# A change to a kernel

A Trainium2 kernel in raw Bass. Each change is traced through the code before it is run; then its result is given, and at the end why.

## The inputs

From the reference program:

~~~python
kernel_name = 'mk_seq_postln_d2_jaxref_r8_d6b08e'
~~~

The reference program's inputs, by name, type and shape:

~~~text
L0_attn_embedding: float32 [4, 1024, 128]
L0_attn_Wq: float32 [128, 128]
L0_attn_bq: float32 [128]
L0_attn_Wk: float32 [128, 128]
L0_attn_bk: float32 [128]
L0_attn_Wv: float32 [128, 128]
L0_attn_bv: float32 [128]
L0_attn_Wo: float32 [128, 128]
L0_attn_bo: float32 [128]
L0_ffn_wqkv: float32 [2, 128, 1536]
L0_ffn_q_scale: float32 [2, 64]
L0_ffn_k_scale: float32 [2, 64]
L0_ffn_wo: float32 [2, 512, 128]
L0_ffn_ln_g: float32 [2, 128]
L0_ffn_ln_b: float32 [2, 128]
L0_ffn_w1: float32 [2, 128, 682]
L0_ffn_b1: float32 [2, 682]
L0_ffn_w2: float32 [2, 341, 128]
L0_ffn_b2: float32 [2, 128]
L1_attn_ln_w: float32 [128]
L1_attn_ln_b: float32 [128]
L1_attn_w_q: float32 [128, 128]
L1_attn_w_kv: float32 [128, 256]
L1_attn_w_o: float32 [128, 128]
L1_attn_theta: float32 []
L1_ffn_w_gate: int32 [384, 128]
L1_ffn_w_up: int32 [384, 128]
L1_ffn_w_down: int32 [128, 384]
~~~

## The kernel

This version passes the check below. Parts that the changes do not touch are left out, as marked.

~~~python
from contextlib import ExitStack
import numpy as np
import concourse.bass as bass
from concourse import mybir
ACT = mybir.ActivationFunctionType
ALU = mybir.AluOpType
AX = mybir.AxisListType
F32 = mybir.dt.float32
BF16 = mybir.dt.bfloat16
I32 = mybir.dt.int32
P = 128
B = 4
S = 1024
D = 128
T = B * S
TILES = T // P
CH = 512
CT = CH // P
H = 16
HD = D // H
# ... lines 21 to 26 left out
class Step:
    def __init__(self, eng, sem, per, i, passed=None):
        self.eng, self.sem, self.per, self.i, self.n, self.passed = eng, sem, per, i, 0, passed
    def done(self, ins):
        self.n += 1
        ins.then_inc(self.sem, 1)
    def wait(self):
        self.eng.wait_ge(self.sem, self.per * self.i + self.n)
    def then_wait(self, ins):
        self.done(ins)
        self.wait()
    def end(self):
        assert self.n == self.per, (self.n, self.per)
# ... lines 40 to 42 left out
    def sb(self, name, shape, dt=F32):
        return self.ctx.enter_context(self.nc.sbuf_tensor(f"{self.tag}_{name}", shape, dt))
    def ps(self, name, shape, dt=F32):
        return self.ctx.enter_context(self.nc.psum_tensor(f"{self.tag}_{name}", shape, dt))
    def sem(self, name):
        handle = self.nc.alloc_semaphore(name=f"{self.tag}_{name}")
        if not self.handles:
            self.ctx.callback(self.clear)
        self.handles.append(handle)
        return handle
# ... lines 53 to 56 left out
    def sems(self, name, n=2):
        return [self.sem(f"{name}{k}") for k in range(n)]
def row_of(vector):
    return vector.rearrange("(a n) -> a n", a=1).partition_broadcast(P)
def column_of(vector):
    return vector.rearrange("(n a) -> n a", a=1)
def pass_on(eng, passed):
    eng.sem_inc(passed, 1)
def norm_stats(nc, dve, st, stats, mv, veps, x):
    for t in range(CT):
        last = nc.vector.bn_stats(stats[:, t, :], x[:, t, :])
    st.then_wait(last)
    pass_on(dve, st.passed)
    for t in range(CT):
        last = nc.vector.bn_aggr(mv[:, t, :], stats[:, t, :])
    st.then_wait(last)
    return nc.vector.tensor_scalar(veps[:, :], mv[:, :, 1], EPS, None, ALU.add)
# ... lines 74 to 76 left out
        ident = s.sb("ident", [P, P])
        w = {n: s.sb("w" + n, [P, D]) for n in "qkv"}
        bias = {n: s.sb("b" + n, [P, 1]) for n in "qk"}
        bqs = s.sb("bqs", [P, 1])
        bvr = s.sb("bvr", [P, D])
        X = s.sb("X", [P, 2, CT, D])
# ... lines 83 to 86 left out
        pT = [s.ps(f"pT{j}", [P, CH]) for j in range(2)]
        pM = {n: [s.ps(f"p{n}{j}", [P, CH]) for j in range(2)] for n in "qkv"}
        weights_in = s.sem("weights_in")
        zeroed = s.sem("zeroed")
        bias_scaled = s.sem("bias_scaled")
        x_in = s.sems("x_in")
        x_turned = s.sems("x_turned")
        xt_ready = s.sems("xt_ready")
        made = {n: s.sems("made" + n) for n in "qkv"}
        taken = {n: s.sems("taken" + n) for n in "qkv"}
        split = {n: s.sems("split" + n) for n in "qk"}
        stored = {n: s.sems("stored" + n) for n in "qk"}
        dve_step = s.sem("dve_step")
# ... lines 100 to 111 left out
                def load(i, j):
                    sp.wait_ge(x_turned[j], i)
                    sp.dma_start(X[:, j], xr[2 * i + j]).then_inc(x_in[j], 16)
                def store(i, j):
                    for n, dst in (("q", q_parts), ("k", k_parts)):
                        sp.wait_ge(split[n][j], i + 1)
                        sp.dma_start(dst.rearrange("a p t -> p a t")[:, :, bass.ds((2 * i + j) * CH, CH)], PT[n][:, j])\
                            .then_inc(stored[n][j], 16)
# ... lines 120 to 189 left out
def phase_l0_heads(nc, ident_d, q_parts, k_parts, v_all, attn):
    UNITS = 2 * H
    NT = S // P
    HQ = S // 2
    QT = HQ // P
# ... lines 195 to 199 left out
        ident = s.sb("ident", [P, P])
# ... lines 201 to 212 left out
        pT = s.ps("pT", [P, HQ])
# ... lines 214 to 260 left out
                def load(h, j):
                    for band, (a, b) in enumerate(PART_PAIRS):
                        rows = slice(band * HD, band * HD + HD)
                        src = q_parts[a, bass.ds(h * HD, HD), :].rearrange("r (b z t) -> r z b t", z=2, b=B)
                        for z in range(2):
                            sp.dma_start(Q[j][rows, z], src[:, z]).then_inc(loaded[j], 16)
                        sp.dma_start(K[j][rows].rearrange("r b t -> r (b t)"), k_parts[b, bass.ds(h * HD, HD), :])\
                            .then_inc(loaded[j], 16)
# ... lines 269 to 450 left out
        ident = s.sb("ident", [P, P])
        w = s.sb("w", [P, D])
        bias = s.sb("bias", [P, D])
        mhalf = s.sb("mhalf", [P, CT])
        A = s.sb("A", [P, 2, CT, D])
        X = s.sb("X", [P, 2, CT, D])
        AT = s.sb("AT", [P, 2, CH])
        Y = s.sb("Y", [P, 2, CT, D])
        Z = s.sb("Z", [P, 2, CT, D])
        stats = s.sb("stats", [P, CT, 6])
        mv = s.sb("mv", [P, 2, CT, 2])
        veps = s.sb("veps", [P, 2, CT])
        rstd = s.sb("rstd", [P, 2, CT])
        pT = [s.ps(f"pT{j}", [P, CH]) for j in range(2)]
        pY = [s.ps(f"pY{j}", [P, CH]) for j in range(2)]
        weights_in = s.sem("weights_in")
        mhalf_set = s.sem("mhalf_set")
        staged = s.sems("staged")
        x_in = s.sems("x_in")
        turned = s.sems("turned")
        at_ready = s.sems("at_ready")
        made = s.sems("made")
# ... lines 473 to 475 left out
        stored = s.sems("stored")
        dve_step = s.sem("dve_step")
        stats_passed = s.sem("stats_passed")
        TURNS = T // CH // 2
# ... lines 480 to 557 left out
WH = 8
WD = 64
INNER = WH * WD
WINDOW = 64
KEYS = WINDOW + P
PAIRS = WH // 2
HALF = WH // 2
def phase_window_attention(nc, tag, ident_d, x_pad, w_qkv, q_scale, k_scale, w_out, tables_d, mask_d, x_out_d):
    NT = S // P
    with ExitStack() as ctx:
        s = Scope(nc, ctx, tag)
        ident = s.sb("ident", [P, P])
        ident16 = s.sb("ident16", [P, P], BF16)
        mhalf = s.sb("mhalf", [P, 2 * WH])
# ... lines 572 to 577 left out
        Hs = s.sb("H", [P, 2, D])
        X = s.sb("X", [P, 2, D])
        HT = s.sb("HT", [P, 2, P])
# ... lines 581 to 587 left out
        QT = s.sb("QT", [P, 2, PAIRS, P])
        KT = s.sb("KT", [P, 2, PAIRS, KEYS])
# ... lines 590 to 593 left out
        Y = s.sb("Y", [P, 2, D])
# ... lines 595 to 598 left out
        weights_in = s.sem("weights_in")
# ... lines 600 to 602 left out
        h_in, x_in, stored = s.sems("h_in"), s.sems("x_in"), s.sems("stored")
# ... lines 604 to 609 left out
        def reach(eng, sem, count):
            if not (isinstance(count, int) and count <= 0):
                eng.wait_ge(sem, count)
        def steps(eng, step):
            for n in range(-2, 1):
                step(n, n % 2)
            with eng.Fori(0, TILES // 2 - 2) as m:
                for u in range(2):
                    step(2 * m + 1 + u, 1 - u)
            for n in range(TILES - 3, TILES + 1):
                step(n, n % 2)
        def live(n):
            return not isinstance(n, int) or 0 <= n < TILES
        with nc.Block() as block:
# ... lines 624 to 628 left out
                def load_h(n, u):
                    reach(sp, turned, n - 1)
                    for half in range(2):
                        cols = slice(half * D // 2, (half + 1) * D // 2)
                        sp.dma_start(Hs[:, u, cols], x_pad[n // NT, bass.ds(n % NT * P + 1 - half, P), cols]).then_inc(h_in[u], 16)
                def load_x(n, u):
                    reach(sp, y_ready, n - 1)
                    sp.dma_start(X[:, u, :], x_pad[n // NT, bass.ds(n % NT * P + 1, P), :]).then_inc(x_in[u], 16)
# ... lines 637 to 650 left out
            def _(pe):
                pe.wait_ge(weights_in, 16 * 7)
                pe.wait_ge(cleared, 4)
                def step(n, u):
# ... lines 655 to 725 left out
            def _(act):
                def step(n, u):
# ... lines 728 to 758 left out
                    if live(n - 1):
                        reach(act, y_ready, n)
                        act.dma_start(x_out_d[(n - 1) // NT, bass.ds((n - 1) % NT * P, P), :], Y[:, 1 - u, :]).then_inc(stored[1 - u], 16)
                    if live(n + 1):
# ... lines 763 to 766 left out
                        for r in range(2):
                            rows = slice(WD * r, WD * r + WD)
# ... lines 769 to 772 left out
                        nc.scalar.copy(V[:, 1 - u, :], pV[:, :]).then_inc(v_ready, 1)
                steps(act, step)
            @block.gpsimd
            def _(pool):
                nc.gpsimd.memset(E[:, :, 0:WINDOW], 0.0).then_inc(cleared, 1)
                nc.gpsimd.memset(KT[:, 0, :, 0:WINDOW], 0.0).then_inc(cleared, 1)
                nc.gpsimd.memset(V[:, 1, :], 0.0).then_inc(cleared, 1)
                nc.gpsimd.memset(QT[:, :, :, :], 0.0).then_inc(cleared, 1)
                nc.gpsimd.memset(mhalf[:, :], -0.5).then_inc(mhalf_set, 1)
                pool.wait_ge(mhalf_set, 1)
                def step(n, u):
                    if not live(n + 2):
                        return
                    k = n + 2
                    pool.wait_ge(spun, k + 1)
                    c = C[:, u, :, :]
                    nc.gpsimd.tensor_tensor(c, c, N[:, :, :], ALU.add).then_inc(added, 1)
                    pool.wait_ge(squares_ready, k + 1)
                    reach(pool, rotated, k)
                    nc.gpsimd.tensor_tensor(inv[:, :], ss[:, :], mhalf[:, :], ALU.pow).then_inc(inv_ready, 1)
                    pool.wait_ge(inv_ready, k + 1)
                    pool.wait_ge(added, k + 1)
                    kk = C[:, u, 1, :].rearrange("p (h d) -> p h d", h=WH)
                    nc.gpsimd.tensor_tensor(kk, kk, inv[:, WH:2 * WH].rearrange("p (h a) -> p h a", a=1).broadcast_to([P, WH, WD]),
                                            ALU.mult).then_inc(rotated, 1)
                    reach(pool, exped[1], k - 1)
                    nc.gpsimd.tensor_tensor(inv_q[:, u, :], ss[:, 0:WH], mhalf[:, 0:WH], ALU.pow).then_inc(inv_q_ready, 1)
                steps(pool, step)
            @block.vector
            def _(dve):
                dve.wait_ge(weights_in, 16 * 7)
                half_d = WD // 2
                for z in range(2):
                    cos, sin = tab[:, 2 * z, :, :], tab[:, 2 * z + 1, :, :]
                    g = scales[:, z, :].rearrange("p (a d) -> p a d", a=1)
                    nc.vector.tensor_tensor(cos, cos, g.broadcast_to([P, NT, WD]), ALU.mult).then_inc(tab_ready, 1)
# ... lines 809 to 813 left out
                nc.vector.tensor_copy(ident16[:, :], ident[:, :]).then_inc(tab_ready, 1)
                dve.wait_ge(tab_ready, 8)
                def step(n, u):
# ... lines 817 to 829 left out
                    if live(n - 1):
# ... lines 831 to 833 left out
                        nc.vector.tensor_tensor(Y[:, 1 - u, :], pO[:, 0:D], X[:, 1 - u, :], ALU.add).then_inc(y_ready, 1)
# ... lines 835 to 844 left out
                    if live(n + 2):
# ... lines 846 to 849 left out
                        for z in range(2):
                            src = pQK[:, z, :].rearrange("p (h d) -> p h d", h=WH)
# ... lines 852 to 855 left out
                            nc.vector.tensor_tensor(cos, src, tc.broadcast_to([P, WH, WD]), ALU.mult)
                            for f in range(2):
                                mine, other = slice(f * half_d, (f + 1) * half_d), slice((1 - f) * half_d, (2 - f) * half_d)
                                last = nc.vector.tensor_tensor(sin[:, :, mine], src[:, :, other], ts[:, :, mine].broadcast_to([P, WH, half_d]),
                                                               ALU.mult)
                        last.then_inc(spun, 1)
                    if live(n + 2):
                        reach(dve, inv_q_ready, k)
                        nc.vector.tensor_reduce(ss[:, :], SQ[:, :, :].rearrange("p z (h d) -> p (z h) d", h=WH), AX.X, ALU.add).then_inc(summed, 1)
                        dve.wait_ge(summed, k + 1)
                        nc.vector.tensor_scalar(ss[:, :], ss[:, :], 1e-24, None, ALU.max).then_inc(squares_ready, 1)
                    if live(n + 1):
                        dve.wait_ge(qk_turned, n + 2)
                        reach(dve, scored[1], n + 1)
                        k = pQK[:, 1, :].rearrange("p (a t) -> p a t", a=PAIRS)
                        nc.vector.tensor_copy(KT[:, 1 - u, :, WINDOW:KEYS], k)
                        if not live(n):
# ... lines 873 to 883 stand in the diff
        mhalf = s.sb("mhalf", [P, CT])
        wg = s.sb("wg", [P, hidden])
        wu = s.sb("wu", [P, hidden])
        wd = s.sb("wd", [P, KT, D])
        Hs = s.sb("H", [P, 2, CT, D])
        X = [s.sb(f"X{r}", [P, 2, CT, D]) for r in range(NR)]
        HT = s.sb("HT", [P, 2, CH])
        G = [s.sb(f"G{k}", [P, CH]) for k in range(KT)]
        U = [s.sb(f"U{k}", [P, 2, CH]) for k in range(KT)]
        Y = s.sb("Y", [P, 2, CT, D])
        Z = s.sb("Z", [P, 2, CT, D])
        stats = s.sb("stats", [P, CT, 6])
        mv = s.sb("mv", [P, 2, 2, CT, 2])
        veps = s.sb("veps", [P, 2, 2, CT])
        rstd = s.sb("rstd", [P, 2, 2, CT])
        pT = s.ps("pT", [P, CH])
# ... lines 900 to 1145 stand in the diff
def phase_l1_attention(nc, tag, ident_d, x_d, ln_w, ln_b, w_q, w_kv, w_o, theta, rope_d, mask1_d, mask2_d, x_out_d):
    NT = S // P
    QUARTER = HD // 2
    with ExitStack() as ctx:
        s = Scope(nc, ctx, tag)
        ident = s.sb("ident", [P, P])
        mhalf = s.sb("mhalf", [P, CT])
        wqkv = s.sb("wqkv", [P, 3 * D])
        wo = s.sb("wo", [P, D])
        gain, bias = s.sb("gain", [P, 1]), s.sb("bias", [P, 1])
        mask1 = s.sb("mask1", [P, H // 2, 2 * HW])
        mask2 = s.sb("mask2", [P, VW])
        th = s.sb("th", [P, 8])
        pos = s.sb("pos", [P, NT])
# ... lines 1160 to 1163 left out
        X = s.sb("X", [P, 2, CT, D])
        R = s.sb("R", [P, 2, CT, D])
        N = s.sb("N", [P, 2, CT, D])
        HT = s.sb("HT", [P, 2, CH])
# ... lines 1168 to 1177 left out
        QT = s.sb("QT", [P, 2, CH])
# ... lines 1179 to 1183 left out
        Y = s.sb("Y", [P, 2, CT, D])
        Z = s.sb("Z", [P, 2, CT, D])
        stats = s.sb("stats", [P, CT, 6])
        mv = s.sb("mv", [P, 2, 2, CT, 2])
        veps = s.sb("veps", [P, 2, 2, CT])
        rstd = s.sb("rstd", [P, 2, 2, CT])
        pT = s.ps("pT", [P, CH])
# ... lines 1191 to 1195 left out
        weights_in = s.sem("weights_in")
# ... lines 1197 to 1199 left out
        x_in, r_in, stored, done = s.sems("x_in"), s.sems("r_in"), s.sems("stored"), s.sems("done")
        var_in, rstd_in, var_out, rstd_out = s.sem("var_in"), s.sem("rstd_in"), s.sem("var_out"), s.sem("rstd_out")
        h_normed, turned, ht_ready = s.sem("h_normed"), s.sem("turned"), s.sem("ht_ready")
        made, v_taken, rotated, kk_ready, qq_ready = (s.sem(n) for n in ("made", "v_taken", "rotated", "kk_ready", "qq_ready"))
# ... lines 1204 to 1208 left out
        a_turned, at_ready, y_made, y_taken = s.sem("a_turned"), s.sem("at_ready"), s.sem("y_made"), s.sem("y_taken")
        dve_step = s.sem("dve_step")
        stats_passed = s.sem("stats_passed")
        in_step, rec_ready = s.sem("in_step"), s.sem("rec_ready")
        setup_step = s.sem("setup_step")
        WEIGHTS = 16 * 11
        with nc.Block() as block:
            def reach(eng, sem, count):
                if not (isinstance(count, int) and count <= 0):
                    eng.wait_ge(sem, count)
# ... lines 1219 to 1224 left out
            def _(sp):
                for dst, src in ((ident[:, :], ident_d), (wqkv[:, 0:D], w_q), (wqkv[:, D:3 * D], w_kv), (wo[:, :], w_o),
# ... lines 1227 to 1229 left out
                    sp.dma_start(dst, src).then_inc(weights_in, 16)
                rows = lambda x: x.rearrange("b (j t p) d -> b j p t d", t=CT, p=P)
                def load_x(i):
                    for j in range(2):
                        reach(sp, h_normed, 2 * i)
                        sp.dma_start(X[:, j], rows(x_d)[i, j]).then_inc(x_in[j], 16)
                def body(i, more):
                    if more:
                        load_x(i + 1)
                    for j in range(2):
                        reach(sp, y_taken, 2 * i)
                        sp.dma_start(R[:, j], rows(x_d)[i, j]).then_inc(r_in[j], 16)
                    for j in range(2):
                        sp.wait_ge(done[j], i + 1)
                        sp.dma_start(rows(x_out_d)[i, j], Z[:, j]).then_inc(stored[j], 16)
                sequences(sp, lambda: load_x(0), body)
                for j in range(2):
                    sp.wait_ge(stored[j], 16 * B)
            @block.gpsimd
            def _(pool):
                nc.gpsimd.memset(mhalf[:, :], -0.5).then_inc(set_up, 1)
# ... lines 1251 to 1255 left out
                def front(i):
                    for j in range(2):
                        pool.wait_ge(var_in, 2 * i + j + 1)
                        nc.gpsimd.tensor_tensor(rstd[:, 0, j], veps[:, 0, j], mhalf[:, :], ALU.pow).then_inc(rstd_in, 1)
# ... lines 1260 to 1275 left out
            def _(pe):
# ... lines 1277 to 1296 left out
                def first():
# ... lines 1298 to 1387 left out
            def _(act):
# ... lines 1389 to 1401 left out
                def first():
# ... lines 1403 to 1438 left out
            def _(dve):
# ... lines 1440 to 1486 left out
                def norm_in(i):
                    st = Step(dve, in_step, 2 * 2, i, stats_passed)
                    for j in range(2):
                        dve.wait_ge(x_in[j], 16 * (i + 1))
                        reach(dve, rstd_in, 2 * i)
                        norm_stats(nc, dve, st, stats, mv[:, 0, j], veps[:, 0, j], X[:, j]).then_inc(var_in, 1)
                    for j in range(2):
                        dve.wait_ge(rstd_in, 2 * i + j + 1)
# ... lines 1495 to 1498 left out
                        last.then_inc(h_normed, 1)
                    st.end()
                def rotate(i, j):
                    c = 2 * i + j
                    dve.wait_ge(made, c + 1)
                    reach(dve, rotated, 2 * c)
                    tiles = slice(j * CT, (j + 1) * CT)
                    for z in range(2):
                        src = pM[z][:, :].rearrange("p (t h d) -> p t h d", t=CT, h=H)
                        dst = Sn[:, z].rearrange("p t (h d) -> p t h d", h=H)
# ... lines 1509 to 1519 left out
                    for z, dst in ((0, QR), (1, KR)):
                        nc.vector.tensor_tensor(dst[:, tiles, :], C[:, z], Sn[:, z], ALU.add).then_inc(rotated, 1)
# ... lines 1522 to 1535 left out
                def first():
# ... lines 1537 to 1541 left out
                def body(i, more):
# ... lines 1543 to 1546 left out
                    cols = slice(2 * (PW + 1), 2 * (PW + 1) + H * HW)
# ... lines 1548 to 1571 left out
                    st = Step(dve, dve_step, 2 * 2, i, stats_passed)
                    for j in range(2):
                        dve.wait_ge(y_made, 2 * i + j + 1)
                        dve.wait_ge(r_in[j], 16 * (i + 1))
                        reach(dve, done[j], i)
                        nc.vector.tensor_tensor(Y[:, j], pM[j][:, :].rearrange("p (t d) -> p t d", t=CT), R[:, j], ALU.add).then_inc(y_taken, 1)
                        dve.wait_ge(y_taken, 2 * i + j + 1)
                        norm_stats(nc, dve, st, stats, mv[:, 1, j], veps[:, 1, j], Y[:, j]).then_inc(var_out, 1)
                    for j in range(2):
                        dve.wait_ge(rstd_out, 2 * i + j + 1)
                        reach(dve, stored[j], 16 * i)
                        for t in range(CT):
                            last = nc.vector.tensor_scalar(Z[:, j, t, :], Y[:, j, t, :], mv[:, 1, j, t, 0:1], rstd[:, 1, j, t:t + 1],
                                                           ALU.subtract, ALU.mult)
                        last.then_inc(done[j], 1)
                    st.end()
                sequences(dve, first, body)
def build(nc, a, out):
    def scratch(name, shape, dt=F32):
        return nc.dram_tensor(name, shape, dt, kind="Internal").ap()
    q_parts = scratch("q_parts", [3, P, T], BF16)
    k_parts = scratch("k_parts", [3, P, T], BF16)
    pad = {n: scratch(n, [B, 1 + S, D]) for n in ("xa", "m0", "l0", "m1")}
    tokens = {n: v[:, 1:1 + S, :] for n, v in pad.items()}
    xb, xc = scratch("xb", [B, S, D]), scratch("xc", [B, S, D])
    with ExitStack() as ctx:
        with ExitStack() as ctx0:
            s0 = Scope(nc, ctx0, "l0")
            v_all = s0.sb("v_all", [P, TILES, D])
            attn = s0.sb("attn", [P, TILES, D])
            phase_l0_project(nc, a["L0_attn_embedding"], a["L0_attn_Wq"], a["L0_attn_bq"], a["L0_attn_Wk"], a["L0_attn_bk"],
                             a["L0_attn_Wv"], a["L0_attn_bv"], a["ident"], q_parts, k_parts, v_all, list(pad.values()), a["zeros"])
            phase_l0_heads(nc, a["ident"], q_parts, k_parts, v_all, attn)
            phase_project_norm(nc, "po", attn, a["L0_attn_Wo"], a["L0_attn_bo"], a["L0_attn_embedding"], tokens["xa"], a["ident"])
        for layer in range(2):
            x0, mid = (pad["xa"], pad["m0"]) if layer == 0 else (pad["l0"], pad["m1"])
            w = {n: a["L0_ffn_" + n][layer] for n in ("wqkv", "q_scale", "k_scale", "wo", "w1", "b1", "w2", "b2", "ln_g", "ln_b")}
            phase_window_attention(nc, f"w{layer}", a["ident"], x0, w["wqkv"], w["q_scale"], w["k_scale"], w["wo"], a["rotary"], a["mask"],
# ... lines 1610 to 1621 stand in the diff
    half_idx = np.arange(0, WD, 2, dtype=f)
    inv_freq = f(1.0) / f(10000.0) ** (half_idx / f(WD))
    t = np.arange(S, dtype=f)
    freqs = np.tile(t[:, None] * inv_freq[None, :], (1, 2))
    base = (half_idx + f(0.4 * WD)) / f(1.4 * WD)
    power = (t - f(S // 2)) / f(WINDOW // 2)
    scale = np.tile(base[None, :] ** power[:, None], (1, 2))
    cos, sin = np.cos(freqs), np.sin(freqs)
    sign = np.where(np.arange(WD) < WD // 2, f(-1), f(1))
    qk_scale = f(8.0)
    tables = np.stack([cos * scale * qk_scale, sin * scale * sign * qk_scale, cos / scale, sin / scale * sign])
    rotary = np.ascontiguousarray(tables.reshape(4, S // P, P, WD).transpose(2, 0, 1, 3)).astype(f)
    behind = np.arange(P)[:, None] - (np.arange(KEYS)[None, :] - WINDOW)
    sees = (behind >= 0) & (behind <= WINDOW)
    mask = np.where(sees, f(0), f(-1e30))[:, None, :].repeat(S // P, 1)
# ... lines 1637 to 1640 left out
    numbers = np.arange(S, dtype=f).reshape(S // P, P).T
# ... lines 1642 to 1661 left out
~~~

## The check

Each version is built for the chip and then run in the instruction-level simulator with its race detector on. The run must end, and the outputs must be finite and agree with the reference within bounds. A version can fail by a data race, a semaphore race, a deadlock, NaN or inf, wrong values, a read of memory that it has not written, or a refusal by the build. The simulator fills memory that was never written with NaN and refuses most reads of bytes that still belong to an earlier tile. The race detector takes semaphore waits and drains, with what follows from them, as order. Queue order serves between TensorE's matmuls and transposes, except in the row-tile case below; on another engine it does not order a compute instruction's write after an earlier compute instruction's read, whatever the distance. It also counts as data races, when nothing orders them, two engines on one PSUM bank and 32-partition quadrant, reads included; two matmuls from different row tiles of one tiling mode into one bank and quadrant; and two Pool instructions in which different Q7 cores both read or both write the same 16 partitions, the cores being counted from each operand's start partition. A wait on an engine's compute instruction covers its earlier compute instructions. Most reads of SBUF or PSUM bytes last written under another tensor's name are refused, padding included.

## Change 1, to the kernel above

~~~diff
--- before.py
+++ after.py
@@ -873,11 +873,11 @@
                             dve.wait_ge(cleared, 4)
                         nc.vector.tensor_copy(KT[:, u, :, 0:WINDOW], k[:, :, P - WINDOW:P]).then_inc(k_ready, 1)
                 steps(dve, step)
-def phase_ffn(nc, tag, c, ident_d, h_pad, residuals, x_out_d, gate, norm_out, ln=None, load_weights=None, hidden=0):
+def phase_ffn(nc, tag, c, ident_d, h_pad, residuals, x_out_d, gate, norm_out, ln, hidden, weights):
     KT = -(-hidden // P)
     width = [min(P, hidden - k * P) for k in range(KT)]
     NR = len(residuals)
-    TURNS = T // CH // 2
+    CHUNKS = T // CH
     with ExitStack() as ctx:
         s = Scope(nc, ctx, tag)
         ident = s.sb("ident", [P, P])
@@ -900,246 +900,263 @@
         pG = [s.ps(f"pG{k}", [P, CH]) for k in range(KT)]
         pU = [s.ps(f"pU{k}", [P, CH]) for k in range(KT)]
         pY = s.ps("pY", [P, CH])
-        weights_in = s.sem("weights_in")
         weights_ready = s.sem("weights_ready")
         weights_turned = s.sem("weights_turned")
         mhalf_set = s.sem("mhalf_set")
-        h_in = s.sems("h_in")
-        x_in = s.sems("x_in")
-        var_in = s.sems("var_in")
-        rstd_in = s.sems("rstd_in")
-        h_normed = s.sems("h_normed")
-        turned = s.sem("turned")
-        ht_ready = s.sem("ht_ready")
-        made = s.sems("made", KT)
-        gated = s.sems("gated", KT)
-        hid_ready = s.sems("hid_ready", KT)
-        y_made = s.sem("y_made")
-        y_taken = s.sem("y_taken")
-        var_out = s.sems("var_out")
-        rstd_out = s.sems("rstd_out")
-        done = s.sems("done")
-        stored = s.sems("stored")
-        dve_step = s.sem("dve_step")
+        h_in, x_in, stored = s.sems("h_in"), s.sems("x_in"), s.sems("stored")
+        var_in, rstd_in, h_normed, turned, ht_ready = (s.sem(n) for n in ("var_in", "rstd_in", "h_normed", "turned", "ht_ready"))
+        made, gated, hid_ready = (s.sems(n, KT) for n in ("made", "gated", "hid_ready"))
+        y_made, y_taken, var_out, rstd_out, done = (s.sem(n) for n in ("y_made", "y_taken", "var_out", "rstd_out", "done"))
+        in_step, out_step = s.sem("in_step"), s.sem("out_step")
         stats_passed = s.sem("stats_passed")
         own = s.sb("own", [P, 2 * KT + 2]) if ln else None
-        if ln:
-            b2r = s.sb("b2r", [P, D])
+        b2r = s.sb("b2r", [P, D]) if ln else None
         with nc.Block() as block:
-            load_weights.nc = nc
-            W = load_weights(block, s, dict(ident=ident, wg=wg, wu=wu, wd=wd, own=own, b2r=b2r if ln else None, ident_d=ident_d,
-                                            weights_in=weights_in, weights_ready=weights_ready, weights_turned=weights_turned,
-                                            pT=pT, pG=pG, width=width))
+            W = weights.place(nc, s, dict(ident=ident, wg=wg, wu=wu, wd=wd, own=own, b2r=b2r, ident_d=ident_d, ready=weights_ready,
+                                          turned=weights_turned, pG=pG, width=width))
+            def reach(eng, sem, count):
+                if not (isinstance(count, int) and count <= 0):
+                    eng.wait_ge(sem, count)
+            def live(n):
+                return not isinstance(n, int) or 0 <= n < CHUNKS
+            def steps(eng, step):
+                for n in range(-2, 1):
+                    step(n, n % 2)
+                with eng.Fori(0, (CHUNKS - 4) // 2) as m:
+                    for u in range(2):
+                        step(2 * m + 1 + u, 1 - u)
+                for n in range((CHUNKS - 4) // 2 * 2 + 1, CHUNKS + 1):
+                    step(n, n % 2)
+            def rows(x, n):
+                return x.rearrange("b (c t p) d -> b c p t d", t=CT, p=P)[n // (S // CH), n % (S // CH)]
             @block.sync
             def _(sp):
-                W.load(sp)
-                rows = lambda x: x.rearrange("b (j t p) d -> b j p t d", t=CT, p=P)
-                def load_h(i, j):
+                def load_h(n, u):
+                    reach(sp, turned, n - 1)
                     if ln:
-                        if not isinstance(i, int):
-                            sp.wait_ge(turned, 2 * i + j - 1)
                         for half in range(2):
                             cols = slice(half * D // 2, (half + 1) * D // 2)
-                            sp.dma_start(Hs[:, j, :, cols], rows(h_pad[:, 1 - half:1 - half + S, cols])[i, j]).then_inc(h_in[j], 16)
-                def load_x(i, j):
-                    sp.wait_ge(done[j], i)
+                            sp.dma_start(Hs[:, u, :, cols], rows(h_pad[:, 1 - half:1 - half + S, cols], n)).then_inc(h_in[u], 16)
+                    else:
+                        sp.dma_start(Hs[:, u], rows(residuals[0], n)).then_inc(h_in[u], 16)
+                def load_x(n, u):
+                    reach(sp, done, n - 1)
                     for r in range(NR):
-                        sp.dma_start(X[r][:, j], rows(residuals[r])[i, j]).then_inc(x_in[j], 16)
-                def store(i, j):
-                    sp.wait_ge(done[j], i + 1)
-                    sp.dma_start(rows(x_out_d)[i, j], Z[:, j]).then_inc(stored[j], 16)
-                for j in range(2):
-                    load_h(0, j)
-                for j in range(2):
-                    load_x(0, j)
-                with sp.Fori(1, TURNS) as i:
-                    for j in range(2):
-                        load_h(i, j)
-                    for j in range(2):
-                        store(i - 1, j)
-                        load_x(i, j)
-                for j in range(2):
-                    store(TURNS - 1, j)
-                for j in range(2):
-                    sp.wait_ge(stored[j], 16 * TURNS)
+                        sp.dma_start(X[r][:, u], rows(residuals[r], n)).then_inc(x_in[u], 16)
+                def store(n, u):
+                    sp.wait_ge(done, n + 1)
+                    sp.dma_start(rows(x_out_d, n), Z[:, u]).then_inc(stored[u], 16)
+                load_h(0, 0)
+                W.load(sp)
+                load_h(1, 1)
+                load_x(0, 0)
+                load_x(1, 1)
+                def step(n, u):
+                    load_h(n, u)
+                    store(n - 2, u)
+                    load_x(n, u)
+                for n in range(2, 4):
+                    step(n, n % 2)
+                with sp.Fori(2, CHUNKS // 2) as m:
+                    for u in range(2):
+                        step(2 * m + u, u)
+                for n in range(CHUNKS - 2, CHUNKS):
+                    store(n, n % 2)
+                for u in range(2):
+                    sp.wait_ge(stored[u], 16 * (CHUNKS // 2))
             @block.gpsimd
             def _(pool):
                 nc.gpsimd.memset(mhalf[:, :], -0.5).then_inc(mhalf_set, 1)
                 pool.wait_ge(mhalf_set, 1)
-                with pool.Fori(0, TURNS) as i:
-                    if ln:
-                        for j in range(2):
-                            pool.wait_ge(var_in[j], i + 1)
-                            nc.gpsimd.tensor_tensor(rstd[:, 0, j], veps[:, 0, j], mhalf[:, :], ALU.pow).then_inc(rstd_in[j], 1)
-                    if norm_out:
-                        for j in range(2):
-                            pool.wait_ge(var_out[j], i + 1)
-                            nc.gpsimd.tensor_tensor(rstd[:, 1, j], veps[:, 1, j], mhalf[:, :], ALU.pow).then_inc(rstd_out[j], 1)
+                def step(n, u):
+                    if ln and live(n + 2):
+                        pool.wait_ge(var_in, n + 3)
+                        nc.gpsimd.tensor_tensor(rstd[:, 0, u], veps[:, 0, u], mhalf[:, :], ALU.pow).then_inc(rstd_in, 1)
+                    if norm_out and live(n - 1):
+                        pool.wait_ge(var_out, n)
+                        nc.gpsimd.tensor_tensor(rstd[:, 1, 1 - u], veps[:, 1, 1 - u], mhalf[:, :], ALU.pow).then_inc(rstd_out, 1)
+                steps(pool, step)
             @block.tensor
             def _(pe):
                 W.turn(pe)
-                with pe.Fori(0, TURNS) as i:
-                    for j in range(2):
+                def step(n, u):
+                    if live(n + 1):
                         if ln:
-                            pe.wait_ge(h_normed[j], i + 1)
+                            pe.wait_ge(h_normed, n + 2)
                         else:
-                            pe.wait_ge(x_in[j], 16 * NR * (i + 1))
-                        pe.wait_ge(ht_ready, 2 * i + j)
-                        src = Hs if ln else X[0]
+                            pe.wait_ge(h_in[1 - u], 16 * ((n + 1 - (1 - u)) // 2 + 1))
+                        reach(pe, ht_ready, n + 1)
                         for t in range(CT):
-                            last = nc.tensor.transpose(pT[:, t * P:(t + 1) * P], src[:, j, t, :], ident[:, :])
+                            last = nc.tensor.transpose(pT[:, t * P:(t + 1) * P], Hs[:, 1 - u, t, :], ident[:, :])
                         last.then_inc(turned, 1)
-                        pe.wait_ge(ht_ready, 2 * i + j + 1)
+                    def up(k):
+                        reach(pe, hid_ready[k], n)
+                        m = width[k]
+                        nc.tensor.matmul(pG[k][0:m, :], wg[:, k * P:k * P + m], HT[:, u, :], start=True, stop=True)
+                        nc.tensor.matmul(pU[k][0:m, :], wu[:, k * P:k * P + m], HT[:, u, :], start=True, stop=True)\
+                            .then_inc(made[k], 1)
+                    if live(n):
+                        pe.wait_ge(ht_ready, n + 1)
+                        for k in range(KT - 1):
+                            up(k)
+                    if live(n - 1):
                         for k in range(KT):
-                            pe.wait_ge(hid_ready[k], 2 * i + j)
-                            m = width[k]
-                            nc.tensor.matmul(pG[k][0:m, :], wg[:, k * P:k * P + m], HT[:, j, :], start=True, stop=True)
-                            nc.tensor.matmul(pU[k][0:m, :], wu[:, k * P:k * P + m], HT[:, j, :], start=True, stop=True)\
-                                .then_inc(made[k], 1)
-                    for j in range(2):
-                        for k in range(KT):
-                            pe.wait_ge(hid_ready[k], 2 * i + j + 1)
-                        pe.wait_ge(y_taken, 2 * i + j)
+                            reach(pe, hid_ready[k], n)
+                        reach(pe, y_taken, n - 1)
                         for t in range(CT):
                             for k in range(KT):
                                 m = width[k]
-                                last = nc.tensor.matmul(pY[:, t * P:(t + 1) * P], U[k][0:m, j, t * P:(t + 1) * P], wd[0:m, k, :],
+                                last = nc.tensor.matmul(pY[:, t * P:(t + 1) * P], U[k][0:m, 1 - u, t * P:(t + 1) * P], wd[0:m, k, :],
                                                         start=(k == 0), stop=(k == KT - 1))
                         last.then_inc(y_made, 1)
+                    if live(n):
+                        up(KT - 1)
+                steps(pe, step)
             @block.scalar
             def _(act):
+                W.load_small(act)
                 act.wait_ge(weights_ready, W.ready)
-                with act.Fori(0, TURNS) as i:
-                    for j in range(2):
-                        act.wait_ge(turned, 2 * i + j + 1)
-                        act.wait_ge(y_made, 2 * i)
-                        if ln:
-                            nc.scalar.activation(HT[:, j, :], pT[:, :], ACT.Identity, bias=own[:, 2 * KT + 1:2 * KT + 2],
-                                                 scale=own[:, 2 * KT:2 * KT + 1]).then_inc(ht_ready, 1)
-                        else:
-                            nc.scalar.copy(HT[:, j, :], pT[:, :]).then_inc(ht_ready, 1)
+                def step(n, u):
+                    if live(n):
                         for k in range(KT):
-                            act.wait_ge(made[k], 2 * i + j + 1)
-                            act.wait_ge(hid_ready[k], 2 * i + j)
+                            act.wait_ge(made[k], n + 1)
+                            reach(act, hid_ready[k], n)
                             m = width[k]
                             bias = own[0:m, k:k + 1] if ln else 0.0
                             nc.scalar.activation(G[k][0:m, :], pG[k][0:m, :], gate, bias=bias, scale=c).then_inc(gated[k], 1)
+                steps(act, step)
             @block.vector
             def _(dve):
                 W.prepare(dve)
                 dve.wait_ge(weights_ready, W.ready)
-                PER = 2 * ((2 if ln else 0) + (2 if norm_out else 0) + NR - 1 + (1 if ln else 0) - (0 if norm_out else 1))
-                with dve.Fori(0, TURNS) as i:
-                    st = Step(dve, dve_step, PER, i, stats_passed)
-                    if ln:
-                        for j in range(2):
-                            dve.wait_ge(h_in[j], 32 * (i + 1))
-                            norm_stats(nc, dve, st, stats, mv[:, 0, j], veps[:, 0, j], Hs[:, j]).then_inc(var_in[j], 1)
-                        for j in range(2):
-                            dve.wait_ge(rstd_in[j], i + 1)
-                            for t in range(CT):
-                                last = nc.vector.tensor_scalar(Hs[:, j, t, :], Hs[:, j, t, :], mv[:, 0, j, t, 0:1], rstd[:, 0, j, t:t + 1],
-                                                               ALU.subtract, ALU.mult)
-                            last.then_inc(h_normed[j], 1)
-                    for j in range(2):
+                ADDS = NR - 1 + (1 if ln else 0)
+                OUT_STEPS = ADDS + 2 if norm_out else ADDS - 1
+                def step(n, u):
+                    def hidden_features(k):
+                        m = width[k]
+                        dve.wait_ge(gated[k], n + 1)
+                        reach(dve, y_made, n - 1)
+                        nc.vector.scalar_tensor_tensor(U[k][0:m, u, :], pU[k][0:m, :], own[0:m, KT + k:KT + k + 1] if ln else c,
+                                                       G[k][0:m, :], ALU.add if ln else ALU.mult, ALU.mult).then_inc(hid_ready[k], 1)
+                    if live(n + 1):
+                        dve.wait_ge(turned, n + 2)
                         for k in range(KT):
-                            m = width[k]
-                            dve.wait_ge(gated[k], 2 * i + j + 1)
-                            dve.wait_ge(y_made, 2 * i)
-                            nc.vector.scalar_tensor_tensor(U[k][0:m, j, :], pU[k][0:m, :], own[0:m, KT + k:KT + k + 1] if ln else c,
-                                                           G[k][0:m, :], ALU.add if ln else ALU.mult, ALU.mult).then_inc(hid_ready[k], 1)
-                    for j in range(2):
-                        dve.wait_ge(y_made, 2 * i + j + 1)
-                        dve.wait_ge(x_in[j], 16 * NR * (i + 1))
-                        dve.wait_ge(done[j], i)
+                            reach(dve, made[k], n)
+                        if ln:
+                            nc.vector.tensor_scalar(HT[:, 1 - u, :], pT[:, :], own[:, 2 * KT:2 * KT + 1], own[:, 2 * KT + 1:2 * KT + 2],
+                                                    ALU.mult, ALU.add).then_inc(ht_ready, 1)
+                        else:
+                            nc.vector.tensor_copy(HT[:, 1 - u, :], pT[:, :]).then_inc(ht_ready, 1)
+                    if ln and live(n + 2):
+                        dve.wait_ge(h_in[u], 32 * ((n + 2 - u) // 2 + 1))
+                        reach(dve, h_normed, n + 2)
+                        st = Step(dve, in_step, 2, n + 2, stats_passed)
+                        norm_stats(nc, dve, st, stats, mv[:, 0, u], veps[:, 0, u], Hs[:, u]).then_inc(var_in, 1)
+                        st.end()
+                    if live(n):
+                        for k in range(KT - 1):
+                            hidden_features(k)
+                    if ln and live(n + 2):
+                        dve.wait_ge(rstd_in, n + 3)
+                        for t in range(CT):
+                            last = nc.vector.tensor_scalar(Hs[:, u, t, :], Hs[:, u, t, :], mv[:, 0, u, t, 0:1], rstd[:, 0, u, t:t + 1],
+                                                           ALU.subtract, ALU.mult)
+                        last.then_inc(h_normed, 1)
+                    if live(n - 1):
+                        o, v = n - 1, 1 - u
+                        reach(dve, y_made, o + 1)
+                        dve.wait_ge(x_in[v], 16 * NR * ((o - v) // 2 + 1))
+                        reach(dve, done, o - 1)
                         y = pY[:, :].rearrange("p (t d) -> p t d", t=CT)
                         if not norm_out:
-                            dve.wait_ge(stored[j], 16 * i)
-                        dst = Y if norm_out else Z
+                            reach(dve, stored[v], 16 * ((o - v) // 2))
                         if ln:
-                            first = nc.vector.tensor_tensor(Y[:, j], y, X[0][:, j], ALU.add)
+                            first = nc.vector.tensor_tensor(Y[:, v], y, X[0][:, v], ALU.add)
                         else:
-                            first = nc.vector.scalar_tensor_tensor(Y[:, j], y, c, X[0][:, j], ALU.mult, ALU.add)
+                            first = nc.vector.scalar_tensor_tensor(Y[:, v], y, c, X[0][:, v], ALU.mult, ALU.add)
                         first.then_inc(y_taken, 1)
-                        dve.wait_ge(y_taken, 2 * i + j + 1)
-                        adds = [X[r][:, j] for r in range(1, NR)]
+                        dve.wait_ge(y_taken, o + 1)
+                        st = Step(dve, out_step, OUT_STEPS, o, stats_passed)
+                        adds = [X[r][:, v] for r in range(1, NR)]
                         if ln:
                             adds.append(b2r[:, :].rearrange("p (t d) -> p t d", t=1).broadcast_to([P, CT, D]))
-                        for n, term in enumerate(adds):
-                            if n == len(adds) - 1 and not norm_out:
-                                nc.vector.tensor_tensor(Z[:, j], Y[:, j], term, ALU.add).then_inc(done[j], 1)
+                        for a, term in enumerate(adds):
+                            if a == len(adds) - 1 and not norm_out:
+                                nc.vector.tensor_tensor(Z[:, v], Y[:, v], term, ALU.add).then_inc(done, 1)
                             else:
-                                st.then_wait(nc.vector.tensor_tensor(Y[:, j], Y[:, j], term, ALU.add))
+                                st.then_wait(nc.vector.tensor_tensor(Y[:, v], Y[:, v], term, ALU.add))
                         if norm_out:
-                            norm_stats(nc, dve, st, stats, mv[:, 1, j], veps[:, 1, j], Y[:, j]).then_inc(var_out[j], 1)
-                    if norm_out:
-                        for j in range(2):
-                            dve.wait_ge(rstd_out[j], i + 1)
-                            dve.wait_ge(stored[j], 16 * i)
-                            for t in range(CT):
-                                last = nc.vector.tensor_scalar(Z[:, j, t, :], Y[:, j, t, :], mv[:, 1, j, t, 0:1], rstd[:, 1, j, t:t + 1],
-                                                               ALU.subtract, ALU.mult)
-                            last.then_inc(done[j], 1)
-                    st.per = st.n
-                    assert st.n == PER, (st.n, PER)
+                            norm_stats(nc, dve, st, stats, mv[:, 1, v], veps[:, 1, v], Y[:, v]).then_inc(var_out, 1)
+                        st.end()
+                    if live(n):
+                        hidden_features(KT - 1)
+                    if norm_out and live(n - 1):
+                        reach(dve, rstd_out, o + 1)
+                        reach(dve, stored[v], 16 * ((o - v) // 2))
+                        for t in range(CT):
+                            last = nc.vector.tensor_scalar(Z[:, v, t, :], Y[:, v, t, :], mv[:, 1, v, t, 0:1], rstd[:, 1, v, t:t + 1],
+                                                           ALU.subtract, ALU.mult)
+                        last.then_inc(done, 1)
+                steps(dve, step)
 class PlainWeights:
     def __init__(self, w1, b1, w2, b2, gain, bias):
         self.src = (w1, b1, w2, b2, gain, bias)
-    def __call__(self, block, s, k):
+    def place(self, nc, s, k):
         self.k = k
-        self.ready = 16 * (3 + 2 * len(k["width"]) + len(k["width"]) + 3)
+        self.ready = 16 * (3 + 3 * len(k["width"]) + 3)
         return self
     def load(self, sp):
         k, (w1, b1, w2, b2, gain, bias) = self.k, self.src
-        hidden, KT = sum(k["width"]), len(k["width"])
-        sem = k["weights_ready"]
-        sp.dma_start(k["ident"][:, :], k["ident_d"]).then_inc(sem, 16)
-        sp.dma_start(k["wu"][:, :], w1[:, 0:hidden]).then_inc(sem, 16)
-        sp.dma_start(k["wg"][:, :], w1[:, hidden:2 * hidden]).then_inc(sem, 16)
+        hidden = sum(k["width"])
+        for dst, src in ((k["ident"], k["ident_d"]), (k["wg"], w1[:, hidden:2 * hidden]), (k["wu"], w1[:, 0:hidden])):
+            sp.dma_start(dst[:, :], src).then_inc(k["ready"], 16)
         for t, m in enumerate(k["width"]):
-            sp.dma_start(k["wd"][0:m, t, :], w2[t * P:t * P + m, :]).then_inc(sem, 16)
-            sp.dma_start(k["own"][0:m, t:t + 1], column_of(b1[hidden + t * P:hidden + t * P + m])).then_inc(sem, 16)
-            sp.dma_start(k["own"][0:m, KT + t:KT + t + 1], column_of(b1[t * P:t * P + m])).then_inc(sem, 16)
-        sp.dma_start(k["own"][:, 2 * KT:2 * KT + 1], column_of(gain)).then_inc(sem, 16)
-        sp.dma_start(k["own"][:, 2 * KT + 1:2 * KT + 2], column_of(bias)).then_inc(sem, 16)
-        sp.dma_start(k["b2r"][:, :], row_of(b2)).then_inc(sem, 16)
+            sp.dma_start(k["wd"][0:m, t, :], w2[t * P:t * P + m, :]).then_inc(k["ready"], 16)
+    def load_small(self, act):
+        k, (w1, b1, w2, b2, gain, bias) = self.k, self.src
+        hidden, KT, own = sum(k["width"]), len(k["width"]), k["own"]
+        act.dma_start(own[:, 2 * KT:2 * KT + 1], column_of(gain)).then_inc(k["ready"], 16)
+        act.dma_start(own[:, 2 * KT + 1:2 * KT + 2], column_of(bias)).then_inc(k["ready"], 16)
+        for t, m in enumerate(k["width"]):
+            act.dma_start(own[0:m, t:t + 1], column_of(b1[hidden + t * P:hidden + t * P + m])).then_inc(k["ready"], 16)
+            act.dma_start(own[0:m, KT + t:KT + t + 1], column_of(b1[t * P:t * P + m])).then_inc(k["ready"], 16)
+        act.dma_start(k["b2r"][:, :], row_of(b2)).then_inc(k["ready"], 16)
     def prepare(self, dve):
         pass
     def turn(self, pe):
-        pe.wait_ge(self.k["weights_ready"], self.ready)
+        pe.wait_ge(self.k["ready"], self.ready)
 class IntWeights:
     def __init__(self, w_gate, w_up, w_down):
         self.src = (w_gate, w_up, w_down)
-    def __call__(self, block, s, k):
-        self.k = k
-        KT = len(k["width"])
-        self.raw = s.sb("raw", [P, 3, KT * P], I32)
-        self.cast = s.sb("cast", [P, 3, KT * P])
-        self.raw_in, self.cast_done, self.bank_read = s.sem("raw_in"), s.sem("cast_done"), s.sem("bank_read")
+    def place(self, nc, s, k):
+        self.nc, self.k = nc, k
+        self.width = P * len(k["width"])
+        self.raw = s.sb("raw", [P, 3, self.width], I32)
+        self.cast = s.sb("cast", [P, 3, self.width])
+        self.raw_in, self.cast_done = s.sem("raw_in"), s.sem("cast_done")
         self.ready = 3
         return self
     def load(self, sp):
         k, (wg, wu, wd) = self.k, self.src
-        KT = len(k["width"])
         sp.dma_start(k["ident"][:, :], k["ident_d"]).then_inc(self.raw_in, 16)
         for z, w in enumerate((wg, wu)):
-            sp.dma_start(self.raw[:, z, :].rearrange("p (t d) -> p t d", t=KT), w.rearrange("(t p) d -> p t d", p=P)).then_inc(self.raw_in, 16)
+            sp.dma_start(self.raw[:, z, :].rearrange("p (t d) -> p t d", d=D), w.rearrange("(t p) d -> p t d", p=P)).then_inc(self.raw_in, 16)
         sp.dma_start(self.raw[:, 2, :], wd).then_inc(self.raw_in, 16)
+    def load_small(self, act):
+        pass
     def prepare(self, dve):
-        dve.wait_ge(self.raw_in, 64)
+        dve.wait_ge(self.raw_in, 16 * 4)
         self.nc.vector.tensor_copy(self.cast[:, :, :], self.raw[:, :, :]).then_inc(self.cast_done, 1)
-        for z in range(3):
-            dve.wait_ge(self.k["weights_turned"], z + 1)
-            dst = (self.k["wg"][:, :], self.k["wu"][:, :], self.k["wd"][:, :, :].rearrange("p t d -> p (t d)"))[z]
-            n = len(self.k["width"]) * P
-            self.nc.vector.tensor_copy(dst, self.k["pG"][z][:, 0:n]).then_inc(self.k["weights_ready"], 1)
+        for z, dst in enumerate((self.k["wg"][:, :], self.k["wu"][:, :], self.k["wd"][:, :, :].rearrange("p t d -> p (t d)"))):
+            dve.wait_ge(self.k["turned"], z + 1)
+            self.nc.vector.tensor_copy(dst, self.k["pG"][z][:, 0:self.width]).then_inc(self.k["ready"], 1)
     def turn(self, pe):
         pe.wait_ge(self.cast_done, 1)
         for z in range(3):
-            for t in range(len(self.k["width"])):
+            for t in range(self.width // P):
                 last = self.nc.tensor.transpose(self.k["pG"][z][:, t * P:(t + 1) * P], self.cast[:, z, t * P:(t + 1) * P], self.k["ident"][:, :])
-            last.then_inc(self.k["weights_turned"], 1)
-        pe.wait_ge(self.k["weights_ready"], self.ready)
+            last.then_inc(self.k["turned"], 1)
+        pe.wait_ge(self.k["ready"], self.ready)
 HW = HD + 1
 SQ2 = HD * HD
 PW = 2 * SQ2
@@ -1610,12 +1627,12 @@
                                    mid[:, 1:1 + S, :])
             last = layer == 1
             phase_ffn(nc, f"f{layer}", 1.0, a["ident"], mid, [mid[:, 1:1 + S, :]] + ([tokens["xa"]] if last else []),
-                      xb if last else tokens["l0"], ACT.Gelu, last, ln=True, hidden=341,
-                      load_weights=PlainWeights(w["w1"], w["b1"], w["w2"], w["b2"], w["ln_g"], w["ln_b"]))
+                      xb if last else tokens["l0"], ACT.Gelu, last, True, 341,
+                      PlainWeights(w["w1"], w["b1"], w["w2"], w["b2"], w["ln_g"], w["ln_b"]))
         phase_l1_attention(nc, "la", a["ident"], xb, a["L1_attn_ln_w"], a["L1_attn_ln_b"], a["L1_attn_w_q"], a["L1_attn_w_kv"], a["L1_attn_w_o"],
                            a["L1_attn_theta"], a["rope"], a["mask1"], a["mask2"], xc)
-        phase_ffn(nc, "f2", 1.0 / 127.0, a["ident"], None, [xc], out, ACT.Silu, True, hidden=384,
-                  load_weights=IntWeights(a["L1_ffn_w_gate"], a["L1_ffn_w_up"], a["L1_ffn_w_down"]))
+        phase_ffn(nc, "f2", 1.0 / 127.0, a["ident"], None, [xc], out, ACT.Silu, True, False, 384,
+                  IntWeights(a["L1_ffn_w_gate"], a["L1_ffn_w_up"], a["L1_ffn_w_down"]))
 _OUTS = [((B, S, D), "float32")]
 def _constants():
     f = np.float32
~~~

### Trace

1. The diff, in order.
- The signature takes `ln, hidden, weights`; `TURNS` becomes `CHUNKS = T // CH` = 8.
- Semaphores: `weights_in` goes; `var_in`, `rstd_in`, `h_normed`, `var_out`, `rstd_out`, `done` become single; `in_step` and `out_step` replace `dve_step`.
- New `reach`, `live`, `steps`, `rows` pipeline the work by chunk.
- Sync: `load_h`, `W.load`, `load_x`, `store` per chunk; f2 now loads `Hs` from `residuals[0]`.
- Pool: `rstd` by chunk.
- Tensor: transpose n+1, up n, down n-1, last up n.
- Scalar: small weight loads, gate only.
- Vector: `HT` from `pT`, norm-in of n+2, hidden of n, output of n-1.
- Weight classes: `place`, `load_small`, renamed keys.
- Calls: positional arguments.

2. Loop coverage. `steps` runs n = -2, -1, 0, then `Fori(0, 2)` gives n = 1, 2, 3, 4 with u = 1, 0, 1, 0, then 5 to 8. Is parity kept? In the loop u is `1 - u` for n = `2 * m + 1 + u`, so u = n % 2. Every chunk 0 to 7 is visited once by each `live` guard. Closed.

3. Weight counts. `self.ready = 16 * (3 + 3 * len(k["width"]) + 3)` with three widths is 240. Sync issues ident, wg, wu and three wd, making 6; scalar issues gain, bias, six own columns and b2r, making 9. 15 × 16 = 240. In f2, DVE increments `ready` three times and `self.ready = 3`. PSUM holds pT, three pG, three pU and pY, which is eight banks as before. `IntWeights` now sets `self.nc` in `place`. Names agree.

4. Step counts. f0: `ADDS` = 1, `OUT_STEPS` = 0, and the only add goes to `Z`, so `st.n` = 0. f1: `ADDS` = 2, `OUT_STEPS` = 4, from two adds and two in `norm_stats`. f2: `ADDS` = 0, `OUT_STEPS` = 2. `in_step` uses 2. The assertions hold.

5. Reuse on VectorE. Could `mv[:, 0, u]` be overwritten by chunk n+2 while chunk n's normalization still reads it? `reach(dve, h_normed, n + 2)` stands in front and covers chunks up to n+1. The output `mv`, `Y` and `rstd` are covered by `reach(dve, done, o - 1)`, and `Z` by the `stored[v]` wait. `stats` is free once `st.then_wait` after `bn_aggr` has passed.

6. Reuse across engines. `HT[:, 1 - u]` for n+1 waits `made[k] >= n` for every k, so chunk n-1's matmuls have read it. `pT` is rewritten after `ht_ready >= n + 1`. `pG[k]` and `pU[k]` wait `hid_ready[k] >= n`, and `hidden_features` follows `gated`, so ACT's read is included. `U[k][:, u]` waits `y_made >= n - 1`. `pY` waits `y_taken >= n - 1`. No open pair is found.

7. New operands. DVE reads `pT` as its only PSUM tensor and takes two fp32 `[P, 1]` scalars from `own`; the Trainium skill's PSUM page allows VectorE PSUM reads and limits an instruction to one PSUM tensor input. The output `HT` is in SBUF. Legal. `own` is written by DMA under `ready`, and DVE waits 240 first.

8. Progress between PE, ACT and DVE. DVE at step n waits `turned >= n + 2`; PE makes that at the head of its step n, after the last `up(KT - 1)` of step n-1, which needs only `hid_ready[2] >= n - 1` from DVE step n-2. DVE's output of n-1 waits `y_made >= n`, which PE issues before `up(KT - 1)` of n, and that precedes DVE's `hidden_features(KT - 1)`. Pool takes `var_in` of n+2 before `var_out` of n-1, DVE's order. These three make progress given loads.

9. Does the sync queue supply loads early enough? Sync's order is: `load_h(0, 0)`, `W.load`, `load_h(1, 1)`, `load_x(0, 0)`, `load_x(1, 1)`, then `step(2, 0)`: `load_h(2, 0)`, `store(0, 0)`, `load_x(2, 0)`; then `step(3, 1)`: `load_h(3, 1)`, `store(1, 1)`.
`load_h(2, 0)` waits `turned >= 1`, produced by PE step -1 once `h_normed >= 1` from DVE step -2. It issues. `store(0, 0)` then does `sp.wait_ge(done, n + 1)`, that is `done >= 1`, and `load_h(3, 1)` stands behind it in the same stream.

10. What must DVE do before `done` reaches 1, in f0? Chunk 0 is output under `if live(n - 1)` at n = 1 (o = 0, v = 0). Earlier in that same step stands `if ln and live(n + 2)`: n + 2 = 3, so `dve.wait_ge(h_in[u], 32 * ((n + 2 - u) // 2 + 1))` with u = 1 asks 32 × ((3 - 1) // 2 + 1) = 64 on `h_in[1]`.
Increments of `h_in[1]` so far: `load_h(1, 1)`, two DMAs, 32. The other 32 belong to `load_h(3, 1)`.
Steps -2, -1 and 0 need chunks 0, 1 and 2, which are supplied. Step 1 needs chunk 3, held behind `done >= 1`.

11. Could anything open that circle? In f0 `norm_out` is False, so `done` is incremented only by the add into `Z[:, v]`, after the `h_in` wait in DVE's program order. No other engine increments `done` or `h_in[1]`. The loads are all on sync; scalar only issues small weights. So sync waits for DVE's `done`, and DVE waits for sync's `load_h(3, 1)`. The circle holds on every schedule. f1 has the same order, with `done` still later in the step. In f2 there is no norm-in: PE step 1 needs only chunk 2, so DVE can finish chunk 0, and the circle is absent there.

12. Weighing. Buffer reuse, counts and operands found no fault in steps 2 to 8. The certain fault is the cycle of steps 9 to 11, reached in the first chunks of f0, before f1 and f2. The forecast is that the run stops with sync at `done >= 1` and vector at `h_in[1] >= 64` in the first feed-forward phase.

Verdict before the run: it deadlocks (chance of passing: 4 in 100).

### Result

The version deadlocked.

~~~text
DeadlockException: Deadlock detected!
simulate(): machine quiescent with 6 timeline(s) still parked — deadlock:
  Core 0: DVE waits for SP, SP waits for DVE.
  The program has branches, so an instruction said to be still to come may never run.
  Core 0: DVE is stuck at I-8803 (EventSemaphore, just before kernel.py:67): f0_h_in1 (Sem104) is 32 and must be >= 64. SP I-8313 (DMACopy, kernel.py:939) would add 16, but comes 2 instructions after I-8309, where SP is stuck; 3 more instructions would add to it.
  Core 0: SP is stuck at I-8309 (DMACopy, kernel.py:948): f0_done (Sem127) is 0 and must be >= 1. DVE I-8851 (TensorTensor, kernel.py:1085) would add 1, but comes 26 instructions after I-8803, where DVE is stuck; 5 more instructions would add to it.
  Core 0: PE is stuck at I-8492 (EventSemaphore, just before kernel.py:990): f0_h_normed (Sem111) is 3 and must be >= 4. DVE I-8834 (TensorScalarPtr, kernel.py:1062) would add 1, but comes 21 instructions after I-8803, where DVE is stuck; 2 more instructions would add to it.
  Core 0: PL is stuck at I-8414 (TensorTensor, kernel.py:974): f0_var_in (Sem109) is 3 and must be >= 4. DVE I-8821 (TensorScalarPtr, kernel.py:73) would add 1, but comes 12 instructions after I-8803, where DVE is stuck; 2 more instructions would add to it.
  Core 0: ACT is stuck at I-8672 (EventSemaphore, just before kernel.py:1026): f0_made0 (Sem114) is 2 and must be >= 3. PE I-8466 (Matmult, kernel.py:996) adds 1 on each pass of its loop, and PE is stuck in that loop at I-8492; 4 more instructions would add to it.
~~~

## Trying a fix

Steps 9 to 11 found this: `f0_h_in1` stays at 32 of 64 and `f0_done` at 0 of 1. The repair must issue chunk n's `load_h` before any sync wait that DVE satisfies only after using it, so stores and `load_x` move back one chunk.

~~~diff
--- before.py
+++ after.py
@@ -954,11 +954,13 @@
                 def step(n, u):
                     load_h(n, u)
-                    store(n - 2, u)
-                    load_x(n, u)
-                for n in range(2, 4):
-                    step(n, n % 2)
+                    store(n - 3, 1 - u)
+                    load_x(n - 1, 1 - u)
+                load_h(2, 0)
+                step(3, 1)
                 with sp.Fori(2, CHUNKS // 2) as m:
                     for u in range(2):
                         step(2 * m + u, u)
+                store(CHUNKS - 3, 1)
+                load_x(CHUNKS - 1, 1)
                 for n in range(CHUNKS - 2, CHUNKS):
                     store(n, n % 2)
~~~

After `load_h(n)` sync waits only for `done >= n - 2`, which DVE reaches in its step n-2 with chunk n already requested. Every chunk is still loaded and stored once: the loop ends at store 4 and `load_x` 6, and the tail adds store 5, `load_x` 7 and stores 6 and 7. The waits guarding each buffer are unchanged. The new risks are the offset `n - 3` in the loop and a race that the deadlock hid; neither shows in the printed code. Chance of passing: 80 in 100.

The patched version stopped with an error in the simulator.

~~~text
ValueError: sem-ge-reg wait on semaphore #127 (f0_done) compares with register DVE_tmp_8853 = -1, which the hardware reads as unsigned 4294967295. A wait value must be between 0 and 2147483647.
~~~

### A second try, on top of the first

The first fault is gone: DVE is past its `h_in[1] >= 64` wait of step 1, and another fault that the deadlock hid now shows. The message reports a wait on `f0_done` with `DVE_tmp_8853` = -1. In the first pass of `Fori`, m = 0 and u = 0 give n = `2 * m + 1 + u` = 1, so o = 0, and `reach(dve, done, o - 1)` asks for -1. `reach` skips a count only if it is a Python int; a register count is always waited for. Change 1 wrote that line. The other loop counts, recounted from n = 1 on DVE, PE, Pool and ACT and from n = 4 on sync, are at least 0. One repair is a count never negative that still covers chunk o-2, whose `Y`, `mv` and `rstd` are reused. `done >= o` does both.

~~~diff
--- before.py
+++ after.py
@@ -1069,5 +1069,5 @@
                         reach(dve, y_made, o + 1)
                         dve.wait_ge(x_in[v], 16 * NR * ((o - v) // 2 + 1))
-                        reach(dve, done, o - 1)
+                        reach(dve, done, o)
                         y = pY[:, :].rearrange("p (t d) -> p t d", t=CT)
                         if not norm_out:
~~~

The count is now 0 at the first pass and o afterwards. DVE issues the `done` increment of chunk o-1 in its previous step, before this wait in program order, so the stronger wait adds no circle. It asks for chunk o-1 as well as o-2, so no reuse loses its guard. In f2 the line behaves alike. What remains is a race or wrong value in parts of the phase not yet simulated. Chance of passing: 82 in 100.

The patched version passed the check.

The passing run confirms both repairs together: sync supplies chunk 3, and no wait count is negative. The sync hunks did not pass alone, and nothing was run on a chip. Both faults are cured. `done >= o` asks for one chunk more than the reuse needs, and stores and `load_x` now follow the next `load_h`. The first forecast named other risks and passed over the -1, which the printed `o - 1` gives.

## Why change 1 failed

Two rules decide the case. A queue must issue a load ahead of any wait that its consumer satisfies only after using that load. Before the change, sync issued both `load_h` of a turn before either `store` of the turn before it, and DVE finished a turn's outputs before asking for the next `h_in`.

The second rule is that a wait count held in a register must be non-negative in each pass, because no test made while building can skip it. It comes from the `isinstance` test in `reach` and from the simulator's error. The old `dve.wait_ge(done[j], i)` started at i = 0 and was safe.

Both rules come from the code and the messages. A chip would hang on the circle too: the Trainium skill's DMA page puts the semaphore wait on the issuing sequencer, and its hang page lists unsatisfiable waits as a cause. Of the second fault, the error itself says that the hardware reads the value as unsigned, which makes it a count that `done` cannot reach here.

The trace in hindsight. Steps 9 to 11 decided the first fault and hold for it; only the clause of step 11 that in f2 "DVE can finish chunk 0" is false, since DVE meets the wait for -1 there too. Step 8 made its progress claim conditional on the loads, but the claim is false even so: with chunk 3 supplied, DVE still meets the wait for -1 at n = 1. The first run confirms the circle in f0 only; that f1 has it and f2 does not follows from the printed code, but no run showed it.

Step 5 named `reach(dve, done, o - 1)` as a guard of `mv`, `Y` and `rstd`, and step 2 put n = 1 inside the loop, but the trace did not put the two together: there the count is -1. The circle stopped DVE before that line, so the fault showed only after the first try. The buffer reuse of steps 5 and 6 was exercised only for the first chunks in the failing version; the patched version ran it to the end, with `done >= o` in place of one of its waits.

To carry over. When a consumer is pipelined to read chunk n+2 before it finishes chunk n-1, check that the loading queue issues that chunk's load ahead of any wait, for a store or for another load, that needs the consumer's later output. Run the first trips with real semaphore counts, the first pass of the loop included: a guard that skips non-positive Python ints does not skip a register that holds -1.
